# A change to a kernel

A Trainium2 kernel in raw Bass. Each change is traced through the code before it is run; then its result is given, and at the end why.

## The inputs

The reference program's inputs, by name, type and shape:

~~~text
x: float32 [32, 256, 128]
adj: float32 [32, 256, 256]
L0_gnn_w_se: float32 [3, 128]
L0_gnn_b_se: float32 [3]
L0_gnn_conv1_w: float32 [128, 128, 1]
L0_gnn_bn1_g: float32 [128]
L0_gnn_bn1_b: float32 [128]
L0_gnn_bn1_m: float32 [128]
L0_gnn_bn1_v: float32 [128]
L0_gnn_conv2_w: float32 [128, 128, 17]
L0_gnn_bn2_g: float32 [128]
L0_gnn_bn2_b: float32 [128]
L0_gnn_bn2_m: float32 [128]
L0_gnn_bn2_v: float32 [128]
L0_gnn_w_msg: float32 [128, 128]
L0_gnn_b_msg: float32 [128]
L0_gnn_w_ih: float32 [384, 256]
L0_gnn_b_ih: float32 [384]
L0_gnn_w_hh: float32 [384, 128]
L0_gnn_b_hh: float32 [384]
L0_ffn_gate_w: float32 [128, 16]
L0_ffn_gate_b: float32 [16]
L0_ffn_w1: float32 [16, 128, 256]
L0_ffn_w2: float32 [16, 128, 256]
L0_ffn_w3: float32 [16, 256, 128]
L1_gnn_W_t: float32 [128, 128]
L1_gnn_b_t: float32 [128]
L1_gnn_W_h: float32 [128, 128]
L1_gnn_theta: float32 [128, 128]
L1_ffn_gate_w: float32 [128, 8]
L1_ffn_gate_b: float32 [8]
L1_ffn_w1: float32 [8, 128, 512]
L1_ffn_b1: float32 [8, 512]
L1_ffn_w2: float32 [8, 512, 128]
L1_ffn_b2: float32 [8, 128]
L2_gnn_W_rel: float32 [128, 128]
L2_gnn_b_rel: float32 [128]
L2_gnn_W_root: float32 [128, 128]
L2_gnn_ln_gamma: float32 [128]
L2_gnn_ln_beta: float32 [128]
L2_ffn_W_fx: float32 [512, 128]
L2_ffn_b_fx: float32 [512]
L2_ffn_W_x: float32 [512, 128]
L2_ffn_b_x: float32 [512]
L2_ffn_W_slice: float32 [64, 64]
L2_ffn_b_slice: float32 [64]
L2_ffn_temperature: float32 [1, 8, 1, 1]
L2_ffn_hy_in_w: float32 [1168, 512]
L2_ffn_hy_conv_w: float32 [640, 3]
L2_ffn_hy_conv_b: float32 [640]
L2_ffn_hy_dt_bias: float32 [8]
L2_ffn_hy_A_log: float32 [8]
L2_ffn_hy_D: float32 [8]
L2_ffn_hy_fcD_w: float32 [8, 512]
L2_ffn_hy_norm_w: float32 [512]
L2_ffn_hy_out_w: float32 [512, 512]
L2_ffn_out_w: float32 [128, 512]
L2_ffn_out_b: float32 [128]
L3_gnn_Wq: float32 [128, 128]
L3_gnn_Wk: float32 [128, 128]
L3_gnn_Wv: float32 [128, 128]
L3_gnn_Wo: float32 [128, 128]
L3_gnn_bo: float32 [128]
L3_ffn_ln1_w: float32 [128]
L3_ffn_ln2_w: float32 [128]
L3_ffn_wq: float32 [128, 128]
L3_ffn_wk: float32 [64, 128]
L3_ffn_wv: float32 [64, 128]
L3_ffn_wo: float32 [128, 128]
L3_ffn_router_w: float32 [8, 128]
L3_ffn_w1: float32 [8, 341, 128]
L3_ffn_w2: float32 [8, 128, 341]
L3_ffn_w3: float32 [8, 341, 128]
~~~

## The kernel

This version passes the check below. Parts that the changes do not touch are left out, as marked.

~~~python
from contextlib import ExitStack
import numpy as np
import concourse.bass as bass
from concourse import mybir
F32 = mybir.dt.float32
F32R = mybir.dt.float32r
I32 = mybir.dt.int32
U32 = mybir.dt.uint32
ALU = mybir.AluOpType
ACT = mybir.ActivationFunctionType
AX = mybir.AxisListType
ds = bass.ds
# ... lines 13 to 110 left out
def wait_past(eng, sem, value):
    if not isinstance(value, int) or value > 0:
        eng.wait_ge(sem, value)
# ... lines 114 to 1611 left out
                        tail_fin(t - 1)
                    pe.wait_ge(xT_ready, t + 1)
                    for k in range(KC):
                        ins = pe.transpose(B[5][:, k * P:(k + 1) * P], xT[:, k, :], c.ident[:])
                    ins.then_inc(xt_ps, 1)
                    pe.wait_ge(bct_ready, t + 1)
                    for d in range(2):
                        ins = mm(B[7][:, d * P:(d + 1) * P], Bt[:], Cpad[:, 2 * d:2 * d + P], start=True, stop=True)
                    for k in range(KC):
                        ins = mm(B[7][:, 2 * P:2 * P + HEADS2], xT[:, k, :], fcd[:, k, :], start=(k == 0), stop=(k == KC - 1))
                    ins.then_inc(G_ps, 1)
                    if more:
                        for k in range(2, 4):
                            fx_piece(t + 1, k)
                            xm_piece(t + 1, k)
                        lg_piece(t + 1, 0)
                        lg_piece(t + 1, 1)
                    def decays(q):
                        d = q // 2
                        pe.wait_ge(a_run_ready, t * 2 + d + 1)
                        if q == 0:
                            pe.wait_ge(gm_ready, t + 1)
                            pe.wait_ge(g8_ready, t + 1)
                        if q >= 2:
                            pe.wait_ge(decay_ready, t * 4 + q - 1)
                        mm(B[6 + q % 2][:], masks[:, 1 - d, :], a_run[d][:, (q % 2) * 4:(q % 2) * 4 + 4, :].rearrange("p a n -> p (a n)"),
                           start=True, stop=True).then_inc(D_ps, 1)
                    decays(0)
                    decays(1)
                    swT_piece(t, par, 0, t + 2 if more else t + 1)
                    decays(2)
                    decays(3)
                    swT_piece(t, par, 1, None)
                    if more:
                        lg_piece(t + 1, 2)
                    swT_piece(t, par, 2, None)
                    pe.wait_ge(decay_ready, t * 4 + 4)
                    pe.wait_ge(xdt_ready, t * 2 + 2)
                    for hd in range(HEADS2):
                        for d in range(2):
                            ins = mm(B[5][:, hd * HD2:(hd + 1) * HD2], decay[2 * d + hd // 4][:, hd % 4, :],
                                     xdt[d][:, hd * HD2:(hd + 1) * HD2], start=(d == 0), stop=(d == 1))
                    ins.then_inc(y_ps, 1)
                    if more:
                        lg_piece(t + 1, 3)
                    swT_piece(t, par, 3, None)
                every_turn(pe, turn)
                tail_y(TURNS - 1, None)
                tail_o(TURNS - 1, None)
                tail_p(TURNS - 1, None)
                tail_fin(TURNS - 1)
HD_G, HD_A = 16, 32
LAYOUT["gnn3"] = Layout(wq=(P, D), wk=(P, D), wv=(P, D), qmask=(P, 2), wo=(P, D), bo=(P, D))
LAYOUT["att3"] = Layout(ln1=(P, 1), wq=(P, D), wq_rot=(P, D), wk=(P, D), wk_rot=(P, D), wv=(P, D), cos=(P, NODES),
                        sin=(P, NODES), far=(P, 384), wo=(P, D))
def phase_attention(nc, c, name):
    L = LAYOUT[name]
    W = c.block[name]
    w = {n: L.view(W, n) for n in L.at}
    B = c.bank
    causal = name == "att3"
    NH = 4 if causal else 8
    U = 2 * NH
    QUADS = U // 4
    SPAN = [(0, 128), (128, 256)] if causal else [(0, 256), (256, 256)]
    BLOCKS = [(0, 0, 0), (1, 0, 128), (1, 1, 256)] if causal else [(0, 0, 0), (1, 0, 128), (0, 1, 256), (1, 1, 384)]
    WIDTH = 384 if causal else 512
    SCORE_BANKS = [B[2], B[3], B[5]] if causal else [B[2], B[3], B[5], B[6]]
    PV_BANK = B[6] if causal else B[7]
    bank_of = [u % len(SCORE_BANKS) for u in range(U)]
    back = []
    for u in range(U):
        k = 1
        while bank_of[(u - k) % U] != bank_of[u]:
            k += 1
        back.append(k)
    LAG_T = 2
    PARITIES = 1 if causal else 2
    def place(u):
        quad, j = u // 4, u % 4
# ... lines 1692 to 1698 stand in the diff
        AT = dict(oT=5, norm_o=5, onT=6, final=8, rows=9, front_n=7, t=8, hT=8, q=9, k=10, v=13)
    with ExitStack() as ctx:
        def sb(n, shape, dt=F32):
            return ctx.enter_context(nc.sbuf_tensor(f"{name}_{n}", shape, dt))
        def sem(n):
            return c.sem(f"{name}_{n}")
        h = sb("h", [P, TT, D])
        hT = sb("hT", [P, TURN])
        qm = [sb(f"qm{i}", [P, PARITIES, TURN]) for i in range(2)]
        kT = [sb(f"kT{i}", [P, TURN]) for i in range(2)]
        VW = 32
        vv = [sb(f"v{i}", [P, TT, NH, VW]) for i in range(2)]
        low = [sb(f"low{u}", [P, 2]) for u in range(4)]
        prob = [sb(f"prob{u}", [P, 512]) for u in range(4)]
        probT = [sb(f"probT{u}", [P, 512]) for u in range(8)]
        sums, rsum = [sb(f"sums{i}", [P, TT, NH]) for i in range(2)], sb("rsum", [P, TT, NH])
        oe = [sb(f"oe{i}", [P, TURN]) for i in range(PARITIES)]
        on, onT = sb("on", [P, TT, D]), sb("onT", [P, TURN])
        if causal:
            t1 = sb("t1", [P, TURN])
            bn2, mv2, ve2, rs2 = sb("bn2", [P, TT, 6]), sb("mv2", [P, TT, 2]), sb("ve2", [P, TT]), sb("rs2", [P, TT])
        else:
            nla = [sb(f"nla{i}", [P, 4, NODES]) for i in range(2)]
            tiny, minus1 = sb("tiny", [P, 1]), sb("minus1", [P, 1])
        (fill, h_ready, hT_ps, hT_ready, q_ps, q_ready, k_ps, k_ready, v_ps, v_ready, sc_ps, low_ready, exp_ready, pt_ps,
         pt_ready, pv_ps, oe_ready, oT_ps, rsum_ready, on_ready, onT_ps, onT_ready, fin_ps, x_sum, x_done) = (sem(n) for n in (
             "fill h_ready hT_ps hT_ready q_ps q_ready k_ps k_ready v_ps v_ready sc_ps low_ready exp_ready pt_ps "
             "pt_ready pv_ps oe_ready oT_ps rsum_ready on_ready onT_ps onT_ready fin_ps x_sum x_done").split())
        if causal:
            (rms, rms2, ve2_ready, rs2_ready, rope) = (sem(n) for n in "rms rms2 ve2_ready rs2_ready rope".split())
        else:
            adj_ready = [sem(f"adj_ready{i}") for i in range(2)]
            (minus1_ready, log_ready, nla_ready) = (sem(n) for n in "minus1_ready log_ready nla_ready".split())
        HT, OT, ONT, FIN = (B[7], (B[7],), B[7], B[7]) if causal else (B[0], (B[0], B[1]), B[0], B[1])
        def lagged(t, u, lag, first, do):
            if u >= lag:
                do(t, u - lag)
            elif not first:
                do(t - 1, u - lag + U)
        with nc.Block() as block:
            @block.sync
            def _(sp):
                if not causal:
                    def load(t, par, first, last):
                        if not first:
                            wait_past(sp, low_ready, (t - 1) * U)
                        sp.dma_start(nla[par][:], c.adj[t]).then_inc(adj_ready[par], 16)
                    every_turn(sp, load)
            @block.gpsimd
            def _(g):
                def front(t, par):
                    if causal:
                        g.wait_ge(ve2_ready, t + 1)
                        g.tensor_tensor(rs2[:], ve2[:], c.minus_half[:, 0:TT], ALU.pow).then_inc(rs2_ready, 1)
                    else:
                        g.wait_ge(log_ready, t + 1)
                        g.tensor_tensor(nla[par][:], nla[par][:], minus1[:, 0:1, None].broadcast_to([P, 4, NODES]),
                                        ALU.mult).then_inc(nla_ready, 1)
                if not causal:
                    g.memset(minus1[:], -1.0).then_inc(minus1_ready, 1)
                    g.wait_ge(minus1_ready, 1)
                front(0, 0)
                def turn(t, par, first, last):
                    if not last:
                        front(t + 1, 1 - par)
                every_turn(g, turn)
            @block.vector
            def _(v):
                if not causal:
                    v.memset(tiny[:], 1e-6)
                    v.memset(vv[0][:, :, :, HD_G:], 0.0)
                    v.memset(vv[1][:, :, :, HD_G:], 0.0).then_inc(fill, 1)
                def front_n(t, par):
                    if not causal:
                        wait_past(v, hT_ps, t)
                        normalise(v, c, t, h).then_inc(h_ready, 1)
                        return
                    for k in range(TT):
                        at = ds(t * TT + k, 1)
                        ins = v.tensor_scalar(c.X1[:, at, :], c.X[:, at, :], c.rstd[:, at], c.shift[:, at], ALU.mult, ALU.add)
# ... lines 1779 to 1879 left out
            def _(a):
# ... lines 1881 to 1919 left out
                def evac_o(t, quad):
# ... lines 1921 to 1926 left out
                    a.activation(oe[parity][:, g * NODES:(g + 1) * NODES], PV_BANK[:, half:half + NODES], ACT.Copy).then_inc(oe_ready, 1)
# ... lines 1928 to 1947 left out
                        if not first:
                            tail(t - 1, u)
                        if not last:
                            if not causal:
                                if u == AT["front_n"]:
                                    log_adj(t + 1, 1 - par)
                                if u == AT["q"]:
                                    evac_q(t + 1, 1 - par)
                                if u == AT["k"]:
                                    evac_k(t + 1, 1 - par)
                            if u == AT["hT"]:
                                evac_hT(t + 1, 1 - par)
                            if u == AT["v"]:
                                evac_v(t + 1, 1 - par)
                every_turn(a, turn)
                for u in range(U - LAG_T, U):
                    evac_T(TURNS - 1, u)
                evac_o(TURNS - 1, QUADS - 1)
                for u in range(U):
                    tail(TURNS - 1, u)
            @block.tensor
            def _(pe):
                mm = pe.matmul
                def to_features(t):
                    pe.wait_ge(h_ready, t + 1)
                    if causal:
                        wait_past(pe, x_sum, t - 2)
                    else:
                        wait_past(pe, onT_ready, t - 1)
                    for k in range(TT):
                        ins = pe.transpose(HT[:, k * P:(k + 1) * P], h[:, k, :], c.ident[:])
                    ins.then_inc(hT_ps, 1)
                def q_proj(t):
                    pe.wait_ge(hT_ready, t + 1)
                    wait_past(pe, v_ready, t)
                    if not causal:
                        wait_past(pe, x_sum, t - 1)
                    ins = mm(B[1][:], w["wq"], hT[:], start=True, stop=True)
                    if causal:
                        ins = mm(B[0][:], w["wq_rot"], hT[:], start=True, stop=True)
                    ins.then_inc(q_ps, 1)
                def k_proj(t):
                    if causal:
                        pe.wait_ge(q_ready, t + 1)
                        mm(B[1][:], w["wk"], hT[:], start=True, stop=True)
                        ins = mm(B[0][:], w["wk_rot"], hT[:], start=True, stop=True)
                    else:
                        ins = mm(B[0][:], w["wk"], hT[:], start=True, stop=True)
                    ins.then_inc(k_ps, 1)
                def v_proj(t):
                    pe.wait_ge(k_ready if causal else q_ready, t + 1)
                    for k in range(TT):
                        ins = mm(B[1][:, k * P:(k + 1) * P], hT[:, k * P:(k + 1) * P], w["wv"], start=True, stop=True)
                    ins.then_inc(v_ps, 1)
                def scores(t, par, units):
                    if units[0] == 0:
                        pe.wait_ge(q_ready, t + 1)
                        pe.wait_ge(k_ready, t + 1)
                    last_of = max(t * U + u - back[u] + 1 for u in units) if isinstance(t, int) else \
                        t * U + max(u - back[u] + 1 for u in units)
                    wait_past(pe, exp_ready, last_of)
                    for qt, (c0, keys) in enumerate(SPAN):
                        for u in units:
                            g, j, parity, _ = place(u)
                            rows_ = slice(32 * j, 32 * j + 32)
                            q0 = g * NODES + qt * P
                            ins = mm(SCORE_BANKS[bank_of[u]][:, c0:c0 + keys], qm[par][rows_, parity, q0:q0 + P],
                                     kT[par][rows_, g * NODES:g * NODES + keys], start=True, stop=True)
                            if qt == 1:
                                ins.then_inc(sc_ps, 1)
                def turn_T(t, u):
                    n = t * U + u
                    pe.wait_ge(exp_ready, n + 1)
                    wait_past(pe, pt_ready, n)
                    for qt, kt, col in BLOCKS:
                        src = SPAN[qt][0] + kt * P
                        ins = pe.transpose(B[4][:, col:col + P], prob[u % 4][:, src:src + P], c.ident[:])
                    ins.then_inc(pt_ps, 1)
                def product_v(t, par, quad):
                    n = t * QUADS + quad
                    pe.wait_ge(pt_ready, t * U + 4 * quad + 4)
                    if quad == 0:
                        pe.wait_ge(v_ready, t + 1)
                    wait_past(pe, oe_ready, n - 1)
                    half = quad % 2 * NODES
                    for kt in range(2):
                        for j in range(4):
                            u = 4 * quad + j
                            g, _, _, i = place(u)
                            pT = probT[u % 8]
                            out = PV_BANK[32 * j:32 * j + 32, half:half + NODES]
                            if causal and kt == 1:
                                dst, src = PV_BANK[32 * j:32 * j + 32, half + P:half + NODES], pT[:, 256:384]
                            else:
                                dst, src = out, pT[:, kt * 256:kt * 256 + 256]
                            ins = mm(dst, vv[par][:, 2 * g + kt, i, :], src, start=(kt == 0), stop=(kt == 1), skip_group_check=True)
                    ins.then_inc(pv_ps, 1)
                def tail(t, u):
                    if u == AT["oT"]:
                        pe.wait_ge(oe_ready, (t + 1) * QUADS)
                        if causal:
                            if isinstance(t, int) and t >= TURNS - 2:
                                wait_past(pe, x_sum, t)
                            else:
                                pe.wait_ge(hT_ready, t + 3)
                        elif not (isinstance(t, int) and t == TURNS - 1):
                            pe.wait_ge(v_ready, t + 2)
                            pe.wait_ge(k_ready, t + 2)
                        for j in range(PARITIES):
                            for k in range(TT):
                                ins = pe.transpose(OT[j][:, k * P:(k + 1) * P], oe[j][:, k * P:(k + 1) * P], c.ident[:])
                        ins.then_inc(oT_ps, 1)
                    if u == AT["onT"]:
                        pe.wait_ge(on_ready, t + 1)
                        for k in range(TT):
                            ins = pe.transpose(ONT[:, k * P:(k + 1) * P], on[:, k, :], c.ident[:])
                        ins.then_inc(onT_ps, 1)
                    if u == AT["final"]:
                        pe.wait_ge(onT_ready, t + 1)
                        for k in range(TT):
                            ins = mm(FIN[:, k * P:(k + 1) * P], onT[:, k * P:(k + 1) * P], w["wo"], start=True, stop=True)
                        ins.then_inc(fin_ps, 1)
                def front(t, u):
                    if u == AT["t"]:
                        to_features(t)
                    if u == AT["q"]:
                        q_proj(t)
                    if u == AT["k"]:
                        k_proj(t)
                    if u == AT["v"]:
                        v_proj(t)
                if not causal:
                    pe.wait_ge(fill, 1)
                to_features(0)
                q_proj(0)
                k_proj(0)
                v_proj(0)
                if not causal:
                    scores(0, 0, (0, 1))
                def turn(t, par, first, last):
                    for u in range(U):
                        if causal:
                            scores(t, par, (u,))
                            lagged(t, u, LAG_T, first, turn_T)
                            if u == 2 and not first:
                                product_v(t - 1, 1 - par, QUADS - 1)
                            if u == 6:
                                product_v(t, par, 0)
                        elif u % 2 == 0:
                            lagged(t, u, LAG_T, first, turn_T)
                            if u + 2 < U:
                                scores(t, par, (u + 2, u + 3))
                            elif not last:
                                scores(t + 1, 1 - par, (0, 1))
                        else:
                            if u == 3 and not first:
                                product_v(t - 1, 1 - par, QUADS - 1)
                            elif u % 4 == 3 and u > 3:
                                product_v(t, par, u // 4 - 1)
                            lagged(t, u, LAG_T, first, turn_T)
                        if not first:
                            tail(t - 1, u)
                        if not last:
                            front(t + 1, u)
                every_turn(pe, turn)
                for u in range(U - LAG_T, U):
                    turn_T(TURNS - 1, u)
# ... lines 2115 to 2144 left out
        c.bank = [ctx.enter_context(nc.psum_tensor(f"bank{i}", [P, 512], F32)) for i in range(8)]
# ... lines 2146 to 2286 left out
~~~

## The check

Each version is built for the chip and then run in the instruction-level simulator with its race detector on. The run must end, and the outputs must be finite and agree with the reference within bounds. A version can fail by a data race, a semaphore race, a deadlock, NaN or inf, wrong values, a read of memory that it has not written, or a refusal by the build. The simulator fills memory that was never written with NaN and refuses most reads of bytes that still belong to an earlier tile. The race detector takes semaphore waits and drains, with what follows from them, as order. Queue order serves between TensorE's matmuls and transposes, except in the row-tile case below; on another engine it does not order a compute instruction's write after an earlier compute instruction's read, whatever the distance. It also counts as data races, when nothing orders them, two engines on one PSUM bank and 32-partition quadrant, reads included; two matmuls from different row tiles of one tiling mode into one bank and quadrant; and two Pool instructions in which different Q7 cores both read or both write the same 16 partitions, the cores being counted from each operand's start partition. A wait on an engine's compute instruction covers its earlier compute instructions. Most reads of SBUF or PSUM bytes last written under another tensor's name are refused, padding included.

## Change 1, to the kernel above

~~~diff
--- before.py
+++ after.py
@@ -1692,7 +1692,7 @@
         g, parity = quad // PARITIES, quad % PARITIES
         return g, j, parity, PARITIES * j + parity
     def evac_on_act(u):
-        return causal or u % 2 == 1
+        return causal
     if causal:
         AT = dict(oT=4, norm_o=4, onT=5, final=6, rows=7, front_n=0, front_h=1, t=2, hT=2, q=3, rope_q=4, k=5, rope_k=6, v=7)
     else:
~~~

### Trace

1. There is one hunk, in `evac_on_act(u)`. It returned `causal or u % 2 == 1` and now returns `causal`. For "att3" the value stays True. For the other attention, "gnn3", odd units change from True to False. The work involved is the evacuation of bank B[4] into `probT[u % 8]`, counted by `pt_ps` and `pt_ready`.

2. Sizes for gnn3: NH = 8, U = 16, QUADS = 4, LAG_T = 2, and four score banks, so every `back[u]` is 4. No shape, bank, tile or semaphore is added. The callers of `evac_on_act` and the bodies of both `evac_T` functions are left out. The Scalar epilogue calls `evac_T(TURNS - 1, u)` for units 14 and 15 without a printed guard, so the test presumably sits inside the helper. The printed lines do not settle this.

3. Can the PE and the evacuating engine meet on B[4]? `turn_T` waits `exp_ready` n+1 and `wait_past(pe, pt_ready, n)`, then writes four 128-column blocks and increments `pt_ps`. For n = 0 there is no `pt_ready` wait. For n = 1 it needs `pt_ready` 1, for n = 17 it needs 17, and the last unit is treated the same way. Transpose n therefore starts only after n evacuations, whichever engine made them. With a single engine, `pt_ready` has a single incrementing stream in gnn3, so no new mixture of increments can meet a wait.

4. Is `probT[u % 8]` overwritten before `product_v` has read it? Unit 8 reuses the tile of unit 0, and quad 0 is consumed at PE iteration u = 7, ahead of the lagged unit 5 there. Unit 8 is transposed at iteration 10, later in the PE queue. Its `pt_ps` increment comes from a later TensorE instruction, and matmuls complete in program order, as the Trainium skill's TensorE page states. Waiting for that increment thus covers quad 0. Units 12 to 15 likewise follow quad 1, read at u = 11. Unit 0 of the next turn is transposed at u = 2, after quad 2 of the old turn at u = 15. Unit 4 is transposed at u = 6, after the old quad 3 at u = 3. So the evacuation's own `pt_ps` wait is enough, on either engine.

5. Does `product_v` still see all its inputs? It waits `pt_ready` t*16 + 4*quad + 4. Quad 0 needs 4, quad 3 of turn 0 needs 16. These are totals, and one engine making all the increments in order satisfies them.

6. What did the Scalar queue lose? It no longer waits on `pt_ps` for odd units. Could its exp write into `prob[u % 4]` have relied on that? The exp for unit u must follow transpose u-4. The exp lines are left out. If exp waits `low_ready` from the Vector queue, and that queue has already passed the evacuation of u-3 or u-4, the order follows from it; an explicit `pt_ps` wait would serve too. Neither can be read off, so no failure is established.

7. Is there a cycle from the longer Vector queue? At u = 1 the PE transposes old unit 15, needing old unit 14 evacuated. At u = 3 it runs old quad 3, needing all 16. At u = 5 it transposes unit 3, needing three evacuations, and then `tail` transposes `oe`. A Vector `norm_o` at u = 5 waiting on `oT_ps` therefore needs only units 0 to 2 evacuated, which belong to Vector iterations 2 to 4 if its lag matches. Scores for u+2 and u+3 need exp only through unit u-1. Low work for unit u uses scores issued at least two PE iterations before. No printed wait closes a loop.

8. Is the moved operation legal? The Vector engine already evacuated even units from B[4] to `probT` in fp32, and it may read PSUM and write SBUF. The odd units have the same shape. Bank B[4] has no other printed user in this phase.

9. Weighing: the printed PE waits count evacuations rather than engines, and reuse of `probT` is closed by the later transpose behind `pt_ps`. The riskiest access is exp writing `prob` without the Scalar engine's former `pt_ps` wait, whose closing line is not printed. The riskiest visible access, the Vector write of odd `probT` tiles, is closed by `ins.then_inc(pt_ps, 1)` in `turn_T`. The forecast is a pass, with residual risk in the unseen Vector and Scalar bodies.

Verdict before the run: it passes the check (chance of passing: 82 in 100).

### Result

The version failed with a data race.

~~~text
PsumBankConflict: PSUM bank conflict (core 0): PE WRITE(bank7) and the earlier Activation READ(bank7) both use PSUM bank 7, partitions 0-31, and nothing orders them: the earlier instruction is Activation instruction #2079 and engine PE is only synchronized with Activation instructions through #2078.
Prior Instruction I-15913 : ACT Activation wait:S[gnn3_pv_ps]>=63 out=[dt.float32@gnn3_oe0_set+256:[[512, 128], [1, 256]]] in=[dt.float32@bank7_set:[[512, 128], [1, 256]], 0, 1, 0] func=ActivationFunctionType.Copy  update:S[gnn3_oe_ready]++1
Current Instruction I-17289 :  PE Matmult wait:S[gnn3_oe_ready]>=62 out=[dt.float32@bank7_set+256:[[512, 32], [1, 256]]] in=[dt.float32@gnn3_probT4_set:[[512, 128], [1, 256]], dt.float32@gnn3_v1_set+544:[[1024, 128], [1, 32]]] start_tensor_calc=True stop_tensor_calc=False tile_size=(128, 32) tile_position=(0, 0) 
~~~

## Trying a fix

The PE line of the message is a `product_v` matmul. `oe_ready` >= 62 is `n - 1`, so `n` = 63: turn 15, quad 3, columns 256 to 511 of bank 7. The Activation line waits `pv_ps` >= 63, so it is `evac_o` copying quad 62 from columns 0 to 255. Its increment makes `oe_ready` 63, which the PE never awaits. The halves differ, but bank and quadrant are the same. Before the change, `pt_ready` 256 counted unit 15's evacuation by Scalar, queued behind that copy. `return causal` moved it to Vector. In the loop a later `exp_ready` wait likely covers each copy; after the last exp none does. The repair must make quad `n` wait for `n` copies. `product_v` is the writer and serves every quad, so the wait belongs there.

~~~diff
--- before.py
+++ after.py
@@ -2029,5 +2029,5 @@
                     if quad == 0:
                         pe.wait_ge(v_ready, t + 1)
-                    wait_past(pe, oe_ready, n - 1)
+                    wait_past(pe, oe_ready, n)
                     half = quad % 2 * NODES
                     for kt in range(2):
~~~

Quad 63 now waits for `oe_ready` 63, the very copy in the message, and every other quad for its predecessor; quad 0 waits for nothing. The copy of quad `n` needs `pv_ps` n+1, so no uncounted increment can overtake the wait. Earlier quads and att3 raised no conflict, so their order likely already held, which makes a deadlock unlikely. The remaining risk is another epilogue access that leaned on Scalar's odd evacuations, in lines left out. Chance of passing: 88 in 100.

The patched version passed the check.

The run confirms that waiting for `n` copies closes the conflict and lets every turn end without deadlock; the patched version was not run on a chip. "Which the PE never awaits" is too strong: `tail` waits `oe_ready` for `(t + 1) * QUADS`, 64 for the last turn, but only after the matmul that collides. Where the loop puts exp and `evac_o` in Scalar's queue is in lines left out, so the cover that a later `exp_ready` wait gives the other quads is inferred. It cures the fault and keeps the change whole. The overlap given up, a product beside the copy of the other half, was never legal, since the copy reads every quadrant of the bank. "Earlier quads and att3 raised no conflict" is unshown for att3: the message does not say that att3 had run.

## Why change 1 failed

The rule is that TensorE and ScalarE may not be on one bank and quadrant together, whatever the columns; it comes from the check and from the Trainium skill's PSUM page, which gives `PSUM_COLLISION` and possibly wrong data. Scalar's odd evacuations behind `pt_ready` protected the last turn, since a wait on an engine's compute instruction covers its earlier compute instructions.

On a chip. It would be harmed whenever the two overlap; not run.

The trace in hindsight. Step 9 went wrong: it forecast a pass and named the Vector write of `probT` as the riskiest visible access, when the one that failed was `product_v`'s write of `PV_BANK`. The gap opened in step 5. Its totals hold for the inputs, "one engine making all the increments in order satisfies them", but it checked `product_v` only through `pt_ready`. It never quoted the next wait, `wait_past(pe, oe_ready, n - 1)`, nor asked which engine's earlier work the `pt_ready` wait had ordered. Step 3 noticed that a single engine now increments `pt_ready` but counted that only as a gain. Step 6 listed the wait ACT lost, not the coverage PE lost.

Putting the last quad's `n` into that wait would have shown one copy left open, with no `scores`, and so no later exp, in the epilogue to stand in. Step 8 looked only at B[4] and step 9 named `prob` and `probT` accesses, so neither visited `PV_BANK`. The counts in steps 4 and 7 hold.

To carry over. When a change moves semaphore increments from one engine to another, list what each wait on that semaphore had also ordered on the old engine. Then recheck PSUM halves that share a bank, above all in the epilogue after the last turn.
